# A change to a kernel

A Trainium2 kernel in raw Bass. Each change is traced through the code before it is run; then its result is given, and at the end why.

## The inputs

From the reference program:

~~~python
kernel_name = 'mk_gnn_ffn_d1_gnn_r32_7e50d7'
~~~

The reference program's inputs, by name, type and shape:

~~~text
x: float32 [3125, 256]
src: int32 [50000]
dst: int32 [50000]
L0_gnn_conv_weight: float32 [256, 256]
L0_gnn_conv_bias: float32 [256]
L0_gnn_self_weight: float32 [256, 256]
L0_gnn_bias: float32 [256]
L0_gnn_gamma: float32 [256]
L0_gnn_beta: float32 [256]
L0_ffn_gate_w: float32 [256, 8]
L0_ffn_gate_b: float32 [8]
L0_ffn_w1: float32 [8, 256, 1024]
L0_ffn_b1: float32 [8, 1024]
L0_ffn_w2: float32 [8, 1024, 256]
L0_ffn_b2: float32 [8, 256]
~~~

## The kernel

This version passes the check below. Parts that the changes do not touch are left out, as marked.

~~~python
from contextlib import ExitStack
from math import ceil
import concourse.bass as bass
from concourse import mybir
ALU = mybir.AluOpType
ACT = mybir.ActivationFunctionType
AX_X = mybir.AxisListType.X
F32 = mybir.dt.float32
F32R = mybir.dt.float32r
BF16 = mybir.dt.bfloat16
I32 = mybir.dt.int32
NT = 25
XG = 5
CN = 5
WIDE = 7
SEG = 4
AB = 4
HB = 4
EPS = 1e-5
ROUND = 12582912.0
PACK = 4096
NOWHERE = 1.0e6
FLT_MAX = 3.4028234663852886e38
CAPACITY_FACTOR = 1.25
INFINITE = 1.0e4
LAST_BANKS = (0, 1, 6, 7)
DIRECT = 15
OLD_HIGH = {15: [0], 16: [1], 17: [2], 24: [3]}
OLD_LOW = {17: [0], 18: [1], 19: [2], 24: [3]}
ONEHOTS = {15: (0, 0), 16: (0, 1), 20: (1, 0), 22: (1, 1)}
def gnn_then_moe(nc, x, src, dst, conv_w, conv_b, self_w, self_b, gamma, beta,
                 gate_w, gate_b, w1, b1, w2, b2, out):
    N, D = x.shape
    E = src.shape[0]
    NX, _, F = w1.shape
    NP = N // NT
    NCH = E // NP
    KD = D // 128
    KF = F // 128
    CAP = max(1, ceil(CAPACITY_FACTOR * N / NX))
    SLOTS = 512
    SP4 = ceil(CAP / 4)
    SC = 4 * SP4
    ROW = D + 4 + NX + D
    TOK, MEAN, RSTD, LGT, ROWX = 0, 1, 2, 4, 4 + NX
    SENT = ROWX + D
    GRP = 100
    ROWE = E // GRP
    BLK = 250
    NB = ROWE // BLK
    HALVES = ((0, KD * F), (KD * F, KD * F + KF * D))
    PAIRS = tuple((t, min(t + 2, NT)) for t in range(0, NT, 2))
    NU = len(PAIRS)
    GROUP_PAIRS = ((0, 1), (1, 3), (3, 5), (5, 7), (7, 9), (9, 11), (11, 13))
    ROUTES = tuple((PAIRS[a][0], PAIRS[z - 1][1]) for a, z in GROUP_PAIRS)
    BY_POOL = NT - 2
    TX = NT // XG
    CHUNKS = N // CN
    CPT = NP // CN
    CG = CHUNKS // NP
    SPAN = 128
    MIDR = NP // 2
    MIDW = CN // 2
    TOP = PACK - 1
    SEGS = ceil(CPT / SEG)
    LN2 = NP + 1
    WIDE_FROM = 6
    SHIFT_AT = 3
    LAG = 3
    NSPLIT, SSPLIT = 112, 112
    LO_AT = 32
# ... lines 72 to 75 left out
    def high_count(t):
        return high_order.index(t) + 1
    def low_count(t):
        return low_order.index(t) + 1
    def xw_bank(t):
        return (2, 3)[t % 2] if t <= DIRECT else (5, 4, 2, 3)[(t - DIRECT - 1) % 4]
# ... lines 82 to 84 left out
    table = nc.dram_tensor("message_table", (N, D), F32).ap()
    keys = nc.dram_tensor("edge_keys", (E,), F32).ap()
    slots = nc.dram_tensor("dispatched_rows", (NX * SLOTS, SENT), F32).ap()
    with ExitStack() as ctx:
        def sb(name, shape, dt=F32):
            return ctx.enter_context(nc.sbuf_tensor(name, shape, dt))
        def sem(name):
            return ctx.enter_context(nc.semaphore(name))
        FB = 4
# ... lines 94 to 99 left out
            def __init__(self, first, last):
                names = list(sizes)
                self.at = arena_at + sum(sizes[k] for k in names[:names.index(first)])
                self.end = arena_at + sum(sizes[k] for k in names[:names.index(last) + 1])
            def place(self, name, shape, dt=F32):
                size = 2 if dt == BF16 else 4
                for n in shape[1:]:
                    size *= n
                t = nc.alloc_sbuf_tensor_at(name, shape, dt, offset=self.at)
                self.at += ceil(size / 32) * 32
                assert self.at <= self.end, name
                return t
        XY = Part("xy", "xy").place("XY", [NP, NT, ROW])
        Y = XY[:, :, 0:D]
        X = XY[:, :, ROW - D:ROW]
        sent = XY[:, :, ROW - SENT:ROW]
        Z = Part("z", "z").place("Z", [NP, NT, D])
        YS = Part("y", "y").place("YS", [NP, NT, 2, D], F32R)
        p = Part("a", "a")
        A = [p.place(f"A{b}", [NP, NT, NP], F32R) for b in range(2)]
        p = Part("oh", "oh")
        OHR = [p.place(f"OHR{b}", [128, CPT, LN2], BF16) for b in range(2)]
        OHV = [p.place(f"OHV{b}", [128, CPT, LN2], BF16) for b in range(2)]
        last_dev = Part("oh", "oh").place("last_dev", [NP, NT - BY_POOL, 2, D])
        def dev_of(t):
            return dev[:, t % 2] if t < BY_POOL else last_dev[:, t - BY_POOL]
# ... lines 126 to 143 left out
        OHW = p.place("OHW", [128, CHUNKS, CN], BF16)
# ... lines 145 to 191 left out
        G = p.place("G", [SP4, 3, 4, SENT])
# ... lines 193 to 197 left out
        def w1_of(a):
            return a[:, 0:KD * F].rearrange("p (k f) -> p k f", k=KD)
        def w2_of(a):
            return a[:, KD * F:].rearrange("p (k d) -> p k d", k=KF)
        empty = sb("empty", [SP4, 1, SENT])
        ident = sb("ident", [128, 128])
        ident_bf = sb("ident_bf", [128, 128], BF16)
        ones = sb("ones", [NP, NP])
        ones_bf = sb("ones_bf", [128, NP], BF16)
        upper = sb("upper", [NP, NP], BF16)
        lane = sb("lane", [NP, NP])
        lane_r = sb("lane_r", [128, LN2], BF16)
        lane_v = sb("lane_v", [128, LN2], BF16)
        base = sb("base", [NP, CG])
        pack_base = sb("pack_base", [NP, CG])
        minus_top = sb("minus_top", [GRP, 1])
        tile0 = sb("tile0", [NP, NT])
        tokid = sb("tokid", [NP, NT])
        rank = sb("rank", [NP, NT, NX])
        eps = sb("eps", [128, 1])
        wg = sb("wg", [128, KD, NX])
        rows = sb("rows", [NP, 2, D])
        b1r = sb("b1r", [NX * KF + 2 * KD, 128])
        b1c = sb("b1c", [128, NX * KF + 2 * KD])
        bn = sb("bn", [128, 8, KD])
        b2x = sb("b2x", [LO_AT + NX, D], F32R)
        share = sb("share", [128, 128])
        gate_row = sb("gate_row", [NP, 1, NX])
        pick_b2 = sb("pick_b2", [LO_AT + NX, NX], F32R)
        within = sb("within", [NP, CG])
        first = sb("first", [NP, CG])
        first_i = sb("first_i", [NP, CG], I32)
        rT2 = sb("rT2", [128, CHUNKS, 2], BF16)
        vT2 = sb("vT2", [128, CHUNKS, 2], BF16)
        found = sb("found", [NP, 1])
        flag = sb("flag", [1, 1], I32)
        stats = sb("stats", [NP, NT, 6])
        mv = sb("mv", [NP, NT, 2])
        std = sb("std", [NP, NT])
        rstd = sb("rstd", [NP, NT])
        nmr = sb("nmr", [NP, NT])
        rstd1 = sb("rstd1", [NP, NT])
        sqdeg = sb("sqdeg", [NP, NT])
        sqdeg2 = sb("sqdeg2", [NP, NT])
        dinv = sb("dinv", [NP, NT])
        shift = sb("shift", [NP, D])
        bias = sb("bias", [NP, D])
        slot_i = sb("slot_i", [NP, NT], I32)
        tok_i = sb("tok_i", [SP4, 2, 4], I32)
        PS = ctx.enter_context(nc.psum_tensor("PS", [128, 8, 512], F32))
        H_BANKS = (0, 1)
        V_BANK, W_BANK, R_BANK, G_BANK = 4, 5, 6, 7
        P_BANKS = (4, 5)
        ZT_BANKS, X2_BANK, H2_BANK, LG_BANKS, CT_BANKS, S_BANK = (0, 1), 2, 3, (4, 5), (6, 7), 6
        W_AT, RV_AT, DEG_AT, BUILD_AT = 6, 9, 14, 17
        ROOTS = {2: 2, 9: 3, 14: 4}
        consts, ident_ready, search_consts = (sem(s) for s in ("consts", "ident_ready", "search_consts"))
        x_ld = [sem(f"x_ld{g}") for g in range(XG)]
        dst_ld, src_ld, wcs_ld, rows_ld, gate_ld, b1_ld, b2_ld = (
            sem(s) for s in ("dst_ld", "src_ld", "wcs_ld", "rows_ld", "gate_ld", "b1_ld", "b2_ld"))
        passed = sem("passed")
        pool_step = sem("pool_step")
        dve_step = sem("dve_step")
        past_ready, in_ready, dst_r_ready, blocks_summed, first_ready = (
            sem(s) for s in ("past_ready", "in_ready", "dst_r_ready", "blocks_summed", "first_ready"))
        key_ready, keys_stored, spans_gathered = (sem(s) for s in ("key_ready", "keys_stored", "spans_gathered"))
        w_split, v_split, w_turned, rv_turned, wT_ready, rT_ready, vT_ready = (
            sem(s) for s in ("w_split", "v_split", "w_turned", "rv_turned", "wT_ready", "rT_ready", "vT_ready"))
        ohw_ready, deg_counted, degsqrt, dinv_ready, nmr0_ready = (
            sem(s) for s in ("ohw_ready", "deg_counted", "degsqrt", "dinv_ready", "nmr0_ready"))
        found_ready, flag_ready = sem("found_ready"), sem("flag_ready")
        wcs_hi_ready, wcs_lo_ready = sem("wcs_hi_ready"), sem("wcs_lo_ready")
        b1_turned, b1_ready = sem("b1_turned"), sem("b1_ready")
        empties_stored = sem("empties_stored")
        var_ready, std_ready, rstd_ready, nmr_ready = (
            sem(s) for s in ("var_ready", "std_ready", "rstd_ready", "nmr_ready"))
        h_ready, xh_ready, h_turned, hT_hi_ready, hT_lo_ready, xw_done, xw_copied = (
            sem(s) for s in ("h_ready", "xh_ready", "h_turned", "hT_hi_ready", "hT_lo_ready", "xw_done", "xw_copied"))
        bias_ready, z_biased = sem("bias_ready"), sem("z_biased")
        y_hi_ready, y_lo_ready = sem("y_hi_ready"), sem("y_lo_ready")
        onehots, a_built, a_copied, own_added, p_done, z_half, z_done = (
            sem(s) for s in ("onehots", "a_built", "a_copied", "own_added", "p_done", "z_half", "z_done"))
        tile_summed, dev_ready, squared, acc_done, sums_done = (
            sem(s) for s in ("tile_summed", "dev_ready", "squared", "acc_done", "sums_done"))
        fx_ld, fx_deg_oh, fx_deg_mm, fx_deg, fx_sq, fx_step, fx_y, fx_stored = (
            sem(s) for s in ("fx_ld", "fx_deg_oh", "fx_deg_mm", "fx_deg", "fx_sq", "fx_step", "fx_y", "fx_stored"))
        fx_staged, fx_located, fx_gathered, fx_onehot, fx_mm, fx_added, fx_acc = (
            sem(s) for s in ("fx_staged", "fx_located", "fx_gathered", "fx_onehot", "fx_mm", "fx_added", "fx_acc"))
        bn_var, bn_std, bn_ready, z_turned, relu_ready, x2_turned, x2_ready = (
            sem(s) for s in ("bn_var", "bn_std", "bn_ready", "z_turned", "relu_ready", "x2_turned", "x2_ready"))
        out_init = sem("out_init")
        gate_centered, var2_ready, std2_ready, rstd2_ready, xT_turned, xT_ready, logits_done = (
            sem(s) for s in ("gate_centered", "var2_ready", "std2_ready", "rstd2_ready", "xT_turned", "xT_ready",
                             "logits_done"))
        picked, carried, counted, slots_ready, scattered = (
            sem(s) for s in ("picked", "carried", "counted", "slots_ready", "scattered"))
        raw_ld = [sem(f"raw_ld{half}") for half in range(2)]
        w_hi_ready, w_lo_ready = sem("w_hi_ready"), sem("w_lo_ready")
        r_ld = [sem(f"r_ld{b}") for b in range(3)]
        rows_normed = sem("rows_normed")
        r_turned, buf_hi_ready, buf_lo_ready, hid_done, hid_relu, hid_hi_ready, hid_lo_ready = (
            sem(s) for s in ("r_turned", "buf_hi_ready", "buf_lo_ready", "hid_done", "hid_relu", "hid_hi_ready",
                             "hid_lo_ready"))
        exped, probs_ready = sem("exped"), sem("probs_ready")
        ffn_done, y_copied, y_ready, finish_step = (
            sem(s) for s in ("ffn_done", "y_copied", "y_ready", "finish_step"))
        b2_zeroed, b2_hi_ready, b2_ready = sem("b2_zeroed"), sem("b2_hi_ready"), sem("b2_ready")
        placed = [sem(f"placed{b}") for b in range(2)]
        NCONST, NSEARCH = 12, 4
        block = ctx.enter_context(nc.Block())
        def one(n):
            return bass.ds(n, 1)
        def hold(eng, s, n):
            eng.wait_ge(s, n)
            eng.sem_inc(passed, 1)
        def past(n):
            return n + CREDIT
        def flat(a):
            return a.rearrange("p a d -> p (a d)")
        def seg_chunks(s):
            return range(s * SEG, min(CPT, (s + 1) * SEG))
        def split(count, at):
            return ((0, at), (at, count))
        def result(e, j):
            if e == NX - 1:
                return PS[0:SP4, LAST_BANKS[j], 0:D]
            return PS[0:SP4, 4 + 2 * (e % 2) + j // 2, j % 2 * D:(j % 2 + 1) * D]
        def count_bank(t, s):
            ring = (6, 7) if t == 0 else (0, 1, 2, 3) if t < WIDE_FROM else (0, 1, 2, 3, 6, 7)
            return ring[(SEGS * t + s) % len(ring)]
        count_banks = [count_bank(t, s) for t in range(NT) for s in range(SEGS)]
        def bank_free(n):
            return max([m + 1 for m in range(n) if count_banks[m] == count_banks[n]], default=0)
        def segments_before(t):
            if t == 0:
                return {8: (0, 1), 12: (2, 3), 16: (4, 5), 20: (6,)}
            if t + 1 < WIDE_FROM:
                return {0: (0, 1), 7: (2, 3), 14: (4, 5), 20: (6,)}
            return {0: (0, 1, 2), 11: (3, 4, 5, 6)}
        assert SEGS == 7
        @block.sync
        def _(sp):
            for c, (v, ready) in enumerate(((dst, dst_ld), (src, src_ld))):
                sp.dma_start(edges[:, c], v.rearrange("(p n) -> p n", p=GRP)).then_inc(ready, 16)
            xt = x.rearrange("(t p) d -> p t d", p=NP)
            def load_x(g):
                for a, z in split(NP, NSPLIT):
                    sp.dma_start(X[a:z, g * TX:(g + 1) * TX, :], xt[a:z, g * TX:(g + 1) * TX, :]).then_inc(x_ld[g], 16)
            for g in range(2):
                load_x(g)
            sp.wait_ge(key_ready, 1)
            sp.dma_start(keys.rearrange("(p n) -> p n", p=GRP), key[:]).then_inc(keys_stored, 16)
            for g in range(2, XG):
                load_x(g)
            for c, v in enumerate((conv_b, self_b)):
                sp.dma_start(rows[:, c], v.rearrange("(a d) -> a d", a=1).to_broadcast([NP, D])).then_inc(rows_ld, 16)
            sp.dma_start(wg[:], gate_w.rearrange("(k p) e -> p k e", p=128)).then_inc(gate_ld, 16)
            sp.dma_start(gate_row[:, 0], gate_b.rearrange("(a e) -> a e", a=1).to_broadcast([NP, NX])).then_inc(gate_ld, 16)
            sp.dma_start(b1r[0:NX * KF], b1.rearrange("e (f p) -> (e f) p", p=128)).then_inc(b1_ld, 16)
            for c, v in enumerate((gamma, beta)):
                at = NX * KF + KD * c
                sp.dma_start(b1r[at:at + KD], v.rearrange("(k p) -> k p", p=128)).then_inc(b1_ld, 16)
            sp.wait_ge(b2_zeroed, 1)
            for a in (0, LO_AT):
                sp.dma_start(b2raw[a:a + NX], b2).then_inc(b2_ld, 16)
            sp.wait_ge(consts, NCONST)
            sp.wait_ge(y_hi_ready, NT)
            for e in range(NX):
                rows_of = slots[e * SLOTS:e * SLOTS + SC, :].rearrange("(p j) c -> p j c", j=4)
                for a, z in split(SP4, SSPLIT):
                    sp.dma_start(rows_of[a:z], empty[a:z].to_broadcast([z - a, 4, SENT])).then_inc(empties_stored, 16)
            def weights(e, first=False):
                sources = (w1[one(e)].rearrange("a (k p) f -> p (a k) f", p=128),
                           w2[one(e)].rearrange("a (k p) d -> p (a k) d", p=128))
                for half, (place, source) in enumerate(zip((w1_of(raw), w2_of(raw)), sources)):
                    if not first:
                        sp.wait_ge(w_hi_ready, 2 * e - 1 + half)
                        sp.wait_ge(w_lo_ready, 2 * e - 1 + half)
                    sp.dma_start(place, source).then_inc(raw_ld[half], 16)
            def load_rows(e):
                rows_of = slots[bass.ds(e * SLOTS, SC), :].rearrange("(p j) c -> p j c", j=4)
                for a, z in split(SP4, SSPLIT):
                    sp.dma_start(G[a:z, e % 3], rows_of[a:z]).then_inc(r_ld[e % 3], 16)
            sp.wait_ge(sums_done, 1)
            weights(0, True)
            ot = out.rearrange("(t p) d -> p t d", p=NP)
            for (a_pair, z_pair), (t0, t1) in zip(GROUP_PAIRS, ROUTES):
                sp.wait_ge(x2_ready, z_pair)
                for a, z in split(NP, NSPLIT):
                    sp.dma_start(ot[a:z, t0:t1, :], X[a:z, t0:t1, :]).then_inc(out_init, 16)
            sp.wait_ge(scattered, 16 * NT)
            load_rows(0)
            weights(1)
            load_rows(1)
            load_rows(2)
            for e in range(2, NX):
# ... lines 394 to 401 left out
        def _(pool):
# ... lines 403 to 411 left out
            pool.memset(empty[:], 0.0).then_inc(pool_step, 1)
            pool.memset(ones[:], 1.0).then_inc(consts, 1)
            pool.memset(eps[:], EPS).then_inc(consts, 1)
            pool.wait_ge(pool_step, 4)
            pool.affine_select(out=ident[:], in_=ident[:], compare_op=ALU.not_equal, fill=1.0, base=0,
                               pattern=[[-1, 128]], channel_multiplier=1).then_inc(ident_ready, 1)
            pool.affine_select(out=ident_bf[:], in_=ident_bf[:], compare_op=ALU.not_equal, fill=1.0, base=0,
                               pattern=[[-1, 128]], channel_multiplier=1).then_inc(ident_ready, 1)
            pool.affine_select(out=upper[:], in_=upper[:], compare_op=ALU.is_ge, fill=0.0, base=0,
                               pattern=[[1, NP]], channel_multiplier=-1).then_inc(consts, 1)
            pool.iota(lane_r[:], [[1, LN2]], base=-MIDR, channel_multiplier=0,
                      allow_small_or_imprecise_dtypes=True).then_inc(consts, 1)
            pool.memset(lane_v[:], 0.0).then_inc(pool_step, 1)
            pool.wait_ge(pool_step, 5)
            pool.iota(lane_v[:, 0:NP], [[WIDE * PACK, NT], [PACK, CN]], base=-MIDW * PACK, channel_multiplier=0,
                      allow_small_or_imprecise_dtypes=True).then_inc(consts, 1)
            pool.iota(lane[:], [[1, NP]], base=0, channel_multiplier=0,
                      allow_small_or_imprecise_dtypes=True).then_inc(consts, 1)
            pool.iota(tile0[:], [[NP, NT]], base=0, channel_multiplier=0,
                      allow_small_or_imprecise_dtypes=True).then_inc(consts, 1)
            pool.iota(tokid[:], [[NP, NT]], base=0, channel_multiplier=1,
                      allow_small_or_imprecise_dtypes=True).then_inc(consts, 1)
            pool.iota(rank[:], [[0, NT], [-SLOTS, NX]], base=NX * SLOTS, channel_multiplier=0,
                      allow_small_or_imprecise_dtypes=True).then_inc(consts, 1)
            pool.memset(empty[:, :, TOK], NOWHERE).then_inc(consts, 1)
            pool.memset(b2raw[:], 0.0).then_inc(b2_zeroed, 1)
            pool.memset(share[:], 1.0 / D).then_inc(consts, 1)
            pool.wait_ge(ident_ready, 1)
            pool.tensor_tensor(pick_b2[:], ident[0:LO_AT + NX, 0:NX], ident[0:LO_AT + NX, LO_AT:LO_AT + NX],
                               ALU.add).then_inc(consts, 1)
            def layernorm(t):
                if t % TX == 0:
                    pool.wait_ge(rstd_ready, t // TX + 1)
                if t >= HB:
                    pool.wait_ge(h_turned, t - HB + 1)
                pool.tensor_scalar(h[:, t % HB], X[:, t, :], mv[:, t, 0:1], rstd[:, t:t + 1],
                                   ALU.subtract, ALU.mult).then_inc(h_ready, 1)
            pool.wait_ge(first_ready, 1)
            pool.wait_ge(keys_stored, 16)
            for g in range(CG):
                pool.indirect_dma_start(
                    out=kg[:, g, :], out_offset=None, in_=keys.rearrange("(a n) -> a n", a=1),
                    in_offset=bass.IndirectOffsetOnAxis(ap=first_i[:, g:g + 1], axis=1)).then_inc(spans_gathered, 16)
            for t in range(TX, NT):
                layernorm(t)
            pool.wait_ge(bias_ready, 1)
            def add_bias(g):
                if g == 0:
                    pool.wait_ge(xw_copied, NT)
                piece = Z[:, g * TX:(g + 1) * TX, :]
                pool.tensor_tensor(piece, piece, bias[:].unsqueeze(1).to_broadcast([NP, TX, D]),
                                   ALU.add).then_inc(z_biased, 1)
            def add_own(t):
                pool.wait_ge(a_copied, SEGS * (t + 1))
                own = A[(t + 1) % 2][:, t, :]
                pool.tensor_tensor(own, own.bitcast(F32), ident[0:NP, 0:NP], ALU.add).then_inc(own_added, 1)
            def accumulate(t):
                pool.wait_ge(squared, t + 1)
                pool.wait_ge(acc_done, t + 1)
                pool.tensor_tensor(acc[:], acc[:], dev[:, t % 2], ALU.add).then_inc(acc_done, 1)
            for t in range(NT):
                add_own(t)
                if t == 0:
                    pool.wait_ge(onehots, 3)
                if t < XG:
                    add_bias(t)
                if t == 0:
                    pool.memset(acc[:], 0.0).then_inc(acc_done, 1)
                if t >= LAG + 1:
                    accumulate(t - LAG - 1)
            for t in range(NT - LAG - 1, BY_POOL):
                accumulate(t)
            pool.wait_ge(flag_ready, 1)
            late = pool.value_load(flag[0:1, 0:1], min_val=0, max_val=E)
            with pool.If(late > 0):
                pool.wait_ge(z_done, NT)
                for c, v in enumerate((dst, src)):
                    pool.dma_start(fx_i[:, c], v.rearrange("(p c) -> p c", p=NP)).then_inc(fx_ld, 16)
                pool.wait_ge(fx_y, 1)
                pool.dma_start(table.rearrange("(t p) d -> p t d", p=NP), Y).then_inc(fx_stored, 16)
                pool.wait_ge(fx_stored, 16)
                with pool.Fori(0, NCH) as c:
                    hold(pool, fx_staged, c + 1)
                    pool.indirect_dma_start(
                        out=fx_G[:], out_offset=None, in_=table,
                        in_offset=bass.IndirectOffsetOnAxis(ap=fx_idx[:, 0:1], axis=0)).then_inc(fx_gathered, 16)
            for n, (t0, t1) in enumerate(ROUTES):
                pool.wait_ge(slots_ready, n + 1)
                for t in range(t0, t1):
                    if t == 0:
                        pool.wait_ge(empties_stored, 32 * NX)
                    pool.indirect_dma_start(
                        out=slots, out_offset=bass.IndirectOffsetOnAxis(ap=slot_i[:, t:t + 1], axis=0),
                        in_=sent[:, t, :], in_offset=None,
                        bounds_check=NX * SLOTS - 1, oob_is_err=False).then_inc(scattered, 16)
            pool.wait_ge(out_init, 32 * len(ROUTES))
            for e in range(NX):
                for j in range(4):
                    pool.wait_ge(y_ready, 4 * e + j + 1)
                    pool.indirect_dma_start(
                        out=out, out_offset=bass.IndirectOffsetOnAxis(ap=tok_i[:, e % 2, j:j + 1], axis=0),
                        in_=yb[:, e % 2, j, :], in_offset=None,
                        bounds_check=N - 1, oob_is_err=False).then_inc(placed[e % 2], 16)
        @block.scalar
        def _(act):
            for k in range(KD):
                act.dma_start(wcs[:, k, 0:D], conv_w[k * 128:(k + 1) * 128, :]).then_inc(wcs_ld, 16)
                act.dma_start(wcs[:, k, D:2 * D], self_w[k * 128:(k + 1) * 128, :]).then_inc(wcs_ld, 16)
            act.wait_ge(search_consts, NSEARCH)
            act.wait_ge(dst_ld, 16)
            act.activation(dst_r[:], edges[:, 0], ACT.Identity, bias=minus_top[:]).then_inc(dst_r_ready, 1)
            act.wait_ge(wcs_ld, 16 * 2 * KD)
            act.activation(wcs_hi[:], wcs[:], ACT.Copy).then_inc(wcs_hi_ready, 1)
            act.wait_ge(consts, NCONST)
            def root(g):
                act.wait_ge(var_ready, g + 1)
                act.activation(std[:, g * TX:(g + 1) * TX], mv[:, g * TX:(g + 1) * TX, 1], ACT.Sqrt,
                               bias=eps[0:NP, 0:1]).then_inc(std_ready, 1)
            def layernorm(t):
                if t >= HB:
                    act.wait_ge(h_turned, t - HB + 1)
                act.activation(h[:, t % HB], X[:, t, :], ACT.Identity, bias=nmr[:, t:t + 1],
                               scale=rstd[:, t:t + 1]).then_inc(h_ready, 1)
            def copy_hT(t):
                act.wait_ge(h_turned, t + 1)
                if t >= 2:
                    act.wait_ge(xw_done, t - 1)
                act.activation(hT_hi[:, t % 2], PS[:, H_BANKS[t % 2], 0:KD * NP].rearrange("p (k n) -> p k n", k=KD),
                               ACT.Copy).then_inc(hT_hi_ready, 1)
            def copy_xw(t):
                act.wait_ge(xw_done, t + 1)
                if t < DIRECT:
                    act.activation(Y[:, t, :], PS[0:NP, xw_bank(t), 0:D], ACT.Copy)
                else:
                    if t == DIRECT:
                        act.wait_ge(dinv_ready, 1)
                    act.activation(YS[:, t, 0, :], PS[0:NP, xw_bank(t), 0:D], ACT.Copy,
                                   scale=dinv[:, t:t + 1]).then_inc(y_hi_ready, 1)
                act.activation(Z[:, t, :], PS[0:NP, xw_bank(t), D:2 * D], ACT.Copy).then_inc(xw_copied, 1)
            def pairs(out, bank, col, n):
                return act.activation(out, PS[:, bank, col:col + n].unsqueeze(2).to_broadcast([128, n, 2]), ACT.Copy)
            def high_messages(t):
                act.activation(YS[:, t, 0, :], Y[:, t, :], ACT.Copy, scale=dinv[:, t:t + 1]).then_inc(y_hi_ready, 1)
            root(0)
            act.wait_ge(nmr0_ready, 1)
            for t in range(HB):
                layernorm(t)
            copy_hT(0)
            layernorm(HB)
            root(1)
            def copy_counts(t, s):
                act.wait_ge(a_built, SEGS * t + s + 1)
                if s == 0 and t >= 2:
                    act.wait_ge(p_done, t - 1)
                c = seg_chunks(s)
                n = len(c)
                act.activation(
                    A[(t + 1) % 2][:, :, c[0] * CN:(c[0] + n) * CN].rearrange("p q (c w) -> p c q w", w=CN),
                    PS[0:NP, count_bank(t, s), 0:n * NP].rearrange("p (c q w) -> p c q w", q=NT, w=CN),
                    ACT.Copy).then_inc(a_copied, 1)
            for t in range(NT):
                if t + 1 < NT:
                    copy_hT(t + 1)
                copy_xw(t)
                if t in ROOTS:
                    root(ROOTS[t])
                if t == W_AT + 1:
                    act.wait_ge(w_turned, 1)
                    act.activation(wT[:, 0:4 * NP], PS[:, W_BANK, 0:4 * NP], ACT.Copy)
                    act.activation(wT[:, 4 * NP:], PS[:, G_BANK, 0:NP], ACT.Copy).then_inc(wT_ready, 1)
                if t == RV_AT + 1:
                    act.wait_ge(rv_turned, 1)
                    pairs(rT2[:, 0:4 * NP], R_BANK, 0, 4 * NP)
                    pairs(rT2[:, 4 * NP:], G_BANK, NP, NP).then_inc(rT_ready, 1)
                if t == RV_AT + 2:
                    pairs(vT2[:, 0:4 * NP], V_BANK, 0, 4 * NP)
                    pairs(vT2[:, 4 * NP:], G_BANK, 2 * NP, NP).then_inc(vT_ready, 1)
                if t == W_AT + 2:
                    act.wait_ge(b2_ld, 32)
                    act.activation(b2x[:], b2raw[:], ACT.Copy).then_inc(b2_hi_ready, 1)
                if t == DEG_AT:
                    act.wait_ge(deg_counted, 1)
                    act.activation(sqdeg[:], PS[0:NP, W_BANK, 0:NT], ACT.Sqrt, bias=ones[:, 0:1]).then_inc(degsqrt, 1)
                for q in OLD_HIGH.get(t, []):
                    high_messages(q)
                if 0 <= t - BUILD_AT - 1 < SEGS:
                    copy_counts(0, t - BUILD_AT - 1)
            for q in high_order[high_order.index(NT - 1) + 1 + len(OLD_HIGH[NT - 1]):]:
                high_messages(q)
            def square(t):
                act.wait_ge(dev_ready, t + 1)
                act.activation(dev_of(t)[:, 1], dev_of(t)[:, 0], ACT.Square).then_inc(squared, 1)
# ... lines 604 to 619 left out
            def high_part(e, half):
                a, z = HALVES[half]
                act.wait_ge(raw_ld[half], 16 * (e + 1))
                if e >= 2:
                    act.wait_ge(ffn_done, 4 * (e - 1))
                act.activation(w_hi[e % 2][:, a:z], raw[:, a:z], ACT.Copy).then_inc(w_hi_ready, 1)
# ... lines 626 to 628 left out
            def relu(u):
                t0, t1 = PAIRS[u]
                n = t1 - t0
                act.wait_ge(z_turned, u + 1)
                if u >= 2:
                    act.wait_ge(x2_turned, u - 1)
                turned = PS[:, ZT_BANKS[u % 2], 0:n * KD * NP].rearrange("p (i k n) -> p i k n", i=n, k=KD)
                for k in range(KD):
                    ins = act.activation(rT[:, u % 2, 0:n, k], turned[:, :, k], ACT.Relu, bias=bn[:, 7, k:k + 1],
                                         scale=bn[:, 5, k:k + 1])
                ins.then_inc(relu_ready, 1)
            def root2(u):
                t0, t1 = PAIRS[u]
                act.wait_ge(var2_ready, u + 1)
                act.activation(std[:, t0:t1], sent[:, t0:t1, RSTD], ACT.Sqrt, bias=eps[0:NP, 0:1]).then_inc(std2_ready, 1)
            def copy_xT(u):
                n = PAIRS[u][1] - PAIRS[u][0]
                act.wait_ge(xT_turned, u + 1)
                if u >= 2:
                    act.wait_ge(logits_done, u - 1)
                act.activation(xT[:, u % 2, 0:n], PS[:, H2_BANK, 0:n * KD * NP]
                               .rearrange("p (i k n) -> p i k n", i=n, k=KD), ACT.Copy).then_inc(xT_ready, 1)
# ... lines 651 to 661 left out
            def high_rows(e):
                for k in range(KD):
                    act.wait_ge(r_turned, KD * e + k + 1)
                    act.activation(buf_hi[:, k], PS[:, k, 0:SC], ACT.Copy).then_inc(buf_hi_ready, 1)
# ... lines 666 to 680 left out
            def take_result(e, j):
                act.activation(yb[:, e % 2, j], result(e, j), ACT.Copy,
                               scale=prb[:, e % 2, j:j + 1]).then_inc(y_copied, 1)
            def exponentials(e):
                act.wait_ge(r_ld[e % 3], 32 * (e // 3 + 1))
                act.activation(e8[:, e % 2], G[:, e % 3, :, LGT:LGT + NX], ACT.Exp).then_inc(exped, 1)
            def ready_to_take(e):
                act.wait_ge(probs_ready, e + 1)
                if e >= 2:
                    act.wait_ge(placed[e % 2], 64 * (e // 2))
            high_rows(0)
            act.wait_ge(scattered, 16 * NT)
            act.wait_ge(out_init, 32 * len(ROUTES))
            for e in range(NX):
# ... lines 695 to 710 left out
        def _(pe):
# ... lines 712 to 727 left out
            def turn_h(t):
                pe.wait_ge(h_ready, t + 1)
                if t >= 2:
                    pe.wait_ge(hT_lo_ready, t - 1)
                for c in range(KD):
                    mm = pe.transpose(PS[:, H_BANKS[t % 2], c * NP:(c + 1) * NP], h[:, t % HB, c * 128:(c + 1) * 128], idn)
                mm.then_inc(h_turned, 1)
# ... lines 735 to 752 left out
            def turn_plane(bank, col, plane):
                for g in range(CG - 1):
                    pe.matmul(PS[:, bank, g * NP:(g + 1) * NP], plane[:, g], ident_bf[0:NP, 0:NP], start=True, stop=True)
                return pe.matmul(PS[:, G_BANK, col:col + NP], plane[:, CG - 1], ident_bf[0:NP, 0:NP], start=True, stop=True)
# ... lines 757 to 844 left out
            def keep_clock(bank, n):
                for _ in range(n):
                    pe.matmul(PS[0:NP, bank, 0:4 * NP].rearrange("p (c n) -> p c n", c=4), upper[:],
                              upper[:].unsqueeze(1).to_broadcast([NP, 4, NP]), start=True, stop=True)
            def turn_z(u):
                if u >= 2:
                    pe.wait_ge(relu_ready, u - 1)
                t0, t1 = PAIRS[u]
                for t in range(t0, t1):
                    for k in range(KD):
                        c = (t - t0) * KD + k
                        mm = pe.transpose(PS[:, ZT_BANKS[u % 2], c * NP:(c + 1) * NP], Y[:, t, k * 128:(k + 1) * 128], idn)
                mm.then_inc(z_turned, 1)
            def column_sums(source, c, first=False):
                for k in range(KD):
                    mm = pe.matmul(PS[:, S_BANK, c * KD + k:c * KD + k + 1], source[:, c, k * 128:(k + 1) * 128],
                                   ones[:, 0:1], start=(first and k == 0), stop=False, skip_group_check=True)
                return mm
# ... lines 863 to 880 left out
            def turn_back(u):
                pe.wait_ge(relu_ready, u + 1)
                if u >= 1:
                    pe.wait_ge(x2_ready, u)
                for i in range(PAIRS[u][1] - PAIRS[u][0]):
                    for k in range(KD):
                        mm = pe.transpose(PS[0:NP, X2_BANK, i * D + k * 128:i * D + (k + 1) * 128], rT[:, u % 2, i, k],
                                          ident[:])
                mm.then_inc(x2_turned, 1)
            def turn_x2(u):
                t0, t1 = PAIRS[u]
                if u >= 1:
                    pe.wait_ge(xT_ready, u)
                keep_clock(H2_BANK, 2)
                pe.wait_ge(x2_ready, u + 1)
                for t in range(t0, t1):
                    for k in range(KD):
                        c = (t - t0) * KD + k
                        mm = pe.transpose(PS[:, H2_BANK, c * NP:(c + 1) * NP], X[:, t, k * 128:(k + 1) * 128], idn)
                mm.then_inc(xT_turned, 1)
# ... lines 901 to 915 left out
                def counts(t):
                    return PS[0:NP, bank, (t - t0) * NX:(t1 - t0) * NX].rearrange("p (t e) -> p t e", e=NX)
                def add(row, after, start=False, stop=False):
                    return pe.matmul(counts(after), ones_bf[0:NP], row.unsqueeze(1).to_broadcast([NP, t1 - after, NX]),
                                     start=start, stop=stop, skip_group_check=True)
# ... lines 921 to 942 left out
            def turn_rows(e):
                for k in range(KD):
                    for j in range(4):
                        if k == 0:
                            pe.wait_ge(rows_normed, 4 * e + j + 1)
                        mm = pe.transpose(PS[:, k, j * SP4:(j + 1) * SP4], normed[:, j, k * 128:(k + 1) * 128],
                                          ident[0:SP4, 0:SP4])
                    mm.then_inc(r_turned, 1)
# ... lines 951 to 967 left out
            def bias_row(e, j):
                pe.matmul(result(e, j), pick_b2[:, e:e + 1].to_broadcast([LO_AT + NX, SP4]), b2x[:],
                          start=(e == NX - 1 or j % 2 == 0), stop=False, skip_group_check=True)
            def add_hidden(e, j, f):
                cols = slice(j * SP4, (j + 1) * SP4)
                h, l = w2_of(w_hi[e % 2]), w2_of(w_lo[e % 2])
                o = result(e, j)
                pe.matmul(o, hid_hi[:, f, cols], h[:, f], start=False, stop=False, skip_group_check=True)
                pe.matmul(o, hid_hi[:, f, cols], l[:, f], start=False, stop=False, skip_group_check=True)
                return pe.matmul(o, hid_lo[:, f, cols], h[:, f], start=False, stop=(f == KF - 1), skip_group_check=True)
            def results_ready(e):
                pe.wait_ge(w_hi_ready, 2 * e + 2)
                pe.wait_ge(w_lo_ready, 2 * e + 2)
                if e >= 2:
                    pe.wait_ge(y_copied, 4 * (e - 1))
            pe.wait_ge(xT_ready, NU)
            pe.wait_ge(scattered, 16 * NT)
            keep_clock(H2_BANK, 14)
            turn_rows(0)
# ... lines 987 to 1007 left out
        def _(dve):
            done = [0]
            def link(ins):
                done[0] += 1
                ins.then_inc(dve_step, 1)
                dve.wait_ge(dve_step, done[0])
            def layer_stats(g, ready):
                for t in range(g * TX, (g + 1) * TX):
                    ins = dve.bn_stats(stats[:, t], X[:, t, :])
                link(ins)
                for t in range(g * TX, (g + 1) * TX):
                    ins = dve.bn_aggr(mv[:, t], stats[:, t])
                ins.then_inc(ready, 1)
            def layer_rstd(g, root):
                dve.wait_ge(root, g + 1)
                return dve.reciprocal(rstd[:, g * TX:(g + 1) * TX], std[:, g * TX:(g + 1) * TX])
            def norms(g):
                dve.wait_ge(x_ld[g], 32)
                layer_stats(g, var_ready)
            def low_hT(t):
                dve.wait_ge(hT_hi_ready, t + 1)
                if t >= 2:
                    dve.wait_ge(xw_done, t - 1)
                dve.tensor_tensor(hT_lo[:, t % 2], PS[:, H_BANKS[t % 2], 0:KD * NP].rearrange("p (k n) -> p k n", k=KD),
                                  hT_hi[:, t % 2].bitcast(F32), ALU.subtract).then_inc(hT_lo_ready, 1)
            def rstd_of(g):
                layer_rstd(g, std_ready).then_inc(rstd_ready, 1)
# ... lines 1035 to 1060 left out
            link(layer_rstd(0, std_ready))
            dve.sem_inc(rstd_ready, 1)
            dve.scalar_tensor_tensor(out=nmr[:, 0:TX], in0=mv[:, 0:TX, 0], scalar=-1.0, in1=rstd[:, 0:TX], op0=ALU.mult,
                                     op1=ALU.mult).then_inc(nmr0_ready, 1)
# ... lines 1065 to 1080 left out
            link(dve.tensor_scalar(kw_bf[:], kt[:], (ROUND + MIDW) * PACK, None, ALU.subtract))
            dve.sem_inc(w_split, 1)
            low_hT(6)
            link(dve.scalar_tensor_tensor(out=ks[:], in0=kt[:], scalar=ROUND * PACK, in1=ku[:], op0=ALU.subtract,
# ... lines 1085 to 1120 left out
            def onehot_tile(t):
                if t >= 2:
                    dve.wait_ge(a_built, SEGS * (t - 1))
                for half in range(2):
                    ins = onehot_half(t, half)
                ins.then_inc(onehots, 1)
            def onehot_half(t, half):
                oh, numbers, lanes = ((OHR, rT2, lane_r), (OHV, vT2, lane_v))[half]
                return dve.tensor_tensor(
                    oh[t % 2][:].rearrange("e c (l u) -> e c l u", u=2),
                    numbers[:, t * CPT:(t + 1) * CPT, :].unsqueeze(2).to_broadcast([128, CPT, LN2 // 2, 2]),
                    lanes[:].rearrange("e (l u) -> e l u", u=2).unsqueeze(1).to_broadcast([128, CPT, LN2 // 2, 2]),
                    ALU.is_equal)
            def low_messages(t):
                dve.wait_ge(y_hi_ready, high_count(t))
                dve.scalar_tensor_tensor(out=YS[:, t, 1, :], in0=Y[:, t, :], scalar=dinv[:, t:t + 1],
                                         in1=YS[:, t, 0, :].bitcast(F32), op0=ALU.mult,
                                         op1=ALU.subtract).then_inc(y_lo_ready, 1)
            def low_direct(t):
                dve.wait_ge(xw_copied, t + 1)
                dve.scalar_tensor_tensor(out=YS[:, t, 1, :], in0=PS[0:NP, xw_bank(t), 0:D], scalar=dinv[:, t:t + 1],
                                         in1=YS[:, t, 0, :].bitcast(F32), op0=ALU.mult,
                                         op1=ALU.subtract).then_inc(y_lo_ready, 1)
# ... lines 1144 to 1159 left out
            def finish_tile(t):
                dve.wait_ge(p_done, t + 1)
                if t % TX == 0:
                    dve.wait_ge(z_biased, t // TX + 1)
                p = PS[0:NP, P_BANKS[t % 2], 0:2 * D]
                dve.scalar_tensor_tensor(out=Y[:, t, :], in0=p[:, 0:D], scalar=dinv[:, t:t + 1],
                                         in1=Z[:, t, :], op0=ALU.mult, op1=ALU.add).then_inc(z_half, 1)
                dve.wait_ge(z_half, t + 1)
                dve.scalar_tensor_tensor(out=Y[:, t, :], in0=p[:, D:2 * D], scalar=dinv[:, t:t + 1],
                                         in1=Y[:, t, :], op0=ALU.mult, op1=ALU.add).then_inc(z_done, 1)
            def deviate(t):
                if 2 <= t < BY_POOL:
                    dve.wait_ge(acc_done, t)
                dve.wait_ge(z_done, t + 1)
                dve.tensor_tensor(dev_of(t)[:, 0], Y[:, t, :], shift[:], ALU.subtract).then_inc(dev_ready, 1)
            def add_normed(t):
                dve.tensor_scalar(X[:, t, :], X[:, t, :], rstd1[:, t:t + 1], nmr[:, t:t + 1], ALU.mult,
                                  ALU.add).then_inc(xh_ready, 1)
# ... lines 1178 to 1204 left out
            with dve.If(late > 0):
                steps = 0
                def settle(ins):
                    nonlocal steps
                    steps += 1
                    ins.then_inc(fx_step, 1)
                    dve.wait_ge(fx_step, steps)
# ... lines 1212 to 1231 left out
                settle(dve.tensor_tensor(Y, Y, sqdeg[:].unsqueeze(2).to_broadcast([NP, NT, D]), ALU.mult))
                dve.sem_inc(fx_y, 1)
                for t in range(NT):
                    ins = dve.scalar_tensor_tensor(out=Z[:, t, :], in0=Y[:, t, :], scalar=dinv[:, t:t + 1],
# ... lines 1236 to 1253 left out
                    settle(dve.tensor_tensor(dev[:, 0, 0], Z[:, t, :], shift[:], ALU.subtract))
                    settle(dve.tensor_tensor(dev[:, 0, 1], dev[:, 0, 0], dev[:, 0, 0], ALU.mult))
                    settle(dve.tensor_tensor(acc[:], acc[:], dev[:, 0], ALU.add))
                settle(dve.memset(last_dev[:], 0.0))
                dve.sem_inc(fx_acc, 1)
            dve.wait_ge(xh_ready, NT)
            dve.wait_ge(sums_done, 1)
            dve.wait_ge(b1_ready, 1)
            offset, square, var, root, inverse, scale, mean, lift = (bn[:, c] for c in range(8))
            gains, lifts = (b1c[:, NX * KF + KD * c:NX * KF + KD * (c + 1)] for c in range(2))
            link(dve.tensor_scalar(offset, PS[:, S_BANK, 0:KD], 1.0 / N, None, ALU.mult))
            dve.tensor_tensor(mean, PS[:, S_BANK, 2 * KD:3 * KD], offset, ALU.add)
            link(dve.tensor_tensor(square, offset, offset, ALU.mult))
            dve.scalar_tensor_tensor(out=var, in0=PS[:, S_BANK, KD:2 * KD], scalar=1.0 / N, in1=square,
                                     op0=ALU.mult, op1=ALU.subtract).then_inc(bn_var, 1)
            dve.wait_ge(bn_std, 1)
            link(dve.reciprocal(inverse, root))
            link(dve.tensor_tensor(scale, inverse, gains, ALU.mult))
            link(dve.tensor_tensor(mean, mean, scale, ALU.mult))
            dve.tensor_tensor(lift, lifts, mean, ALU.subtract).then_inc(bn_ready, 1)
            def residual(u):
                t0, t1 = PAIRS[u]
                dve.wait_ge(x2_turned, u + 1)
                dve.tensor_tensor(X[:, t0:t1, :], PS[0:NP, X2_BANK, 0:(t1 - t0) * D].rearrange("p (t d) -> p t d", d=D),
                                  X[:, t0:t1, :], ALU.add).then_inc(x2_ready, 1)
                dve.wait_ge(x2_ready, u + 1)
                for t in range(t0, t1):
                    ins = dve.bn_stats(stats[:, t], X[:, t, :])
                link(ins)
                for t in range(t0, t1):
                    ins = dve.bn_aggr(sent[:, t, MEAN:MEAN + 2], stats[:, t])
                ins.then_inc(var2_ready, 1)
            def layer_norms(u):
                t0, t1 = PAIRS[u]
                dve.wait_ge(std2_ready, u + 1)
                dve.reciprocal(sent[:, t0:t1, RSTD], std[:, t0:t1]).then_inc(rstd2_ready, 1)
            def low_part(e, half):
                a, z = HALVES[half]
                dve.wait_ge(w_hi_ready, 2 * e + half + 1)
                dve.tensor_tensor(w_lo[e % 2][:, a:z], raw[:, a:z], w_hi[e % 2][:, a:z].bitcast(F32),
                                  ALU.subtract).then_inc(w_lo_ready, 1)
            def choose(n):
                t0, t1 = ROUTES[n]
                best, chosen = v25[:, 0, t0:t1], v25[:, 1, t0:t1]
                def wide(a):
                    return a.unsqueeze(2).to_broadcast([NP, t1 - t0, NX])
                logit = PS[0:NP, LG_BANKS[n % 2], 0:(t1 - t0) * NX].rearrange("p (t e) -> p t e", e=NX)
                below, work = sent[:, t0:t1, LGT:LGT + NX], lg[:, t0:t1]
                dve.wait_ge(logits_done, GROUP_PAIRS[n][1])
                dve.wait_ge(rstd2_ready, GROUP_PAIRS[n][1])
                link(dve.tensor_tensor(work, logit, wide(sent[:, t0:t1, RSTD]), ALU.mult))
                link(dve.tensor_tensor(work, work, gate_row[:].to_broadcast([NP, t1 - t0, NX]), ALU.add))
                link(dve.tensor_reduce(best, work, AX_X, ALU.max))
                link(dve.tensor_tensor(below, work, wide(best), ALU.subtract))
                link(dve.scalar_tensor_tensor(out=work, in0=below, scalar=0.0, in1=rank[:, t0:t1], op0=ALU.is_equal,
                                              op1=ALU.mult))
                link(dve.tensor_reduce(chosen, work, AX_X, ALU.max))
                dve.tensor_tensor(pick[:, t0:t1], work, wide(chosen), ALU.is_equal).then_inc(picked, 1)
            def total(n):
                if n + 1 == len(ROUTES):
                    return
                t0, t1 = ROUTES[n]
                dve.wait_ge(picked, n + 1)
                picks = pick[:, t0:t1].rearrange("p t e -> p e t")
                if n == 0:
                    link(dve.tensor_reduce(taken[:], picks, AX_X, ALU.add))
                    dve.tensor_copy(carry[:, 0], taken[:]).then_inc(carried, 1)
                else:
                    link(dve.tensor_reduce(taken[:], picks, AX_X, ALU.add))
                    dve.wait_ge(carried, n)
                    dve.tensor_tensor(carry[:, n % 2], taken[:], carry[:, (n - 1) % 2], ALU.add).then_inc(carried, 1)
            def place(n):
                t0, t1 = ROUTES[n]
                chosen, place, lost = (v25[:, c, t0:t1] for c in range(1, 4))
                work = lg[:, t0:t1]
                counts = PS[0:NP, CT_BANKS[n % 2], 0:(t1 - t0) * NX].rearrange("p (t e) -> p t e", e=NX)
                dve.wait_ge(picked, n + 1)
                dve.wait_ge(counted, n + 1)
                link(dve.tensor_tensor(work, counts, pick[:, t0:t1], ALU.mult))
                link(dve.tensor_reduce(place, work, AX_X, ALU.add))
                dve.tensor_scalar(lost, place, float(CAP), NOWHERE, ALU.is_gt, ALU.mult)
                link(dve.scalar_tensor_tensor(out=place, in0=place, scalar=float(NX * SLOTS - 1), in1=chosen,
                                              op0=ALU.add, op1=ALU.subtract))
                dve.tensor_tensor(slot_i[:, t0:t1], place, lost, ALU.add).then_inc(slots_ready, 1)
            for i in range(NU + 2):
                if i < NU:
                    residual(i)
                groups = [n for n, (a, z) in enumerate(GROUP_PAIRS) if i == z + 1]
                for n in groups:
                    choose(n)
                if i < NU:
                    layer_norms(i)
                for n in groups:
                    place(n)
                    total(n)
            for half in range(2):
                low_part(0, half)
            def norm_rows(e, j0, j1):
                dve.wait_ge(r_ld[e % 3], 32 * (e // 3 + 1))
                if e >= 1:
                    dve.wait_ge(r_turned, KD * e)
                for j in range(j0, j1):
                    dve.tensor_scalar(normed[:, j], G[:, e % 3, j, ROWX:], G[:, e % 3, j, MEAN:MEAN + 1],
                                      G[:, e % 3, j, RSTD:RSTD + 1], ALU.subtract, ALU.mult).then_inc(rows_normed, 1)
            def low_rows(e):
                for k in range(KD):
                    dve.wait_ge(buf_hi_ready, KD * e + k + 1)
                    dve.tensor_tensor(buf_lo[:, k], PS[:, k, 0:SC], buf_hi[:, k].bitcast(F32),
                                      ALU.subtract).then_inc(buf_lo_ready, 1)
            def low_hidden(e, f):
                dve.wait_ge(hid_hi_ready, KF * e + f + 1)
                dve.tensor_tensor(hid_lo[:, f], hid[:, f % 2], hid_hi[:, f].bitcast(F32),
                                  ALU.subtract).then_inc(hid_lo_ready, 1)
            finished = [0]
            def then(ins):
                finished[0] += 1
                ins.then_inc(finish_step, 1)
                dve.wait_ge(finish_step, finished[0])
            def tokens(e):
                dve.wait_ge(r_ld[e % 3], 32 * (e // 3 + 1))
                if e >= 2:
                    dve.wait_ge(placed[e % 2], 64 * (e // 2))
                then(dve.tensor_copy(tok_i[:, e % 2], G[:, e % 3, :, TOK]))
            def probabilities(e):
                dve.wait_ge(exped, e + 1)
                then(dve.tensor_reduce(sum8[:, e % 2], e8[:, e % 2], AX_X, ALU.add))
                dve.reciprocal(prb[:, e % 2], sum8[:, e % 2]).then_inc(probs_ready, 1)
            def take_result(e, j):
                then(dve.tensor_scalar(yb[:, e % 2, j], result(e, j), prb[:, e % 2, j:j + 1], None, ALU.mult))
                dve.sem_inc(y_copied, 1)
            def beyond(e, j0, j1):
                y = yb[:, e % 2, j0:j1].rearrange("p j d -> p (j d)")
                fa, fb = fin_a[:, j0 * D:j1 * D], fin_b[:, j0 * D:j1 * D]
                then(dve.tensor_scalar(fa, y, FLT_MAX, None, ALU.is_le))
                then(dve.scalar_tensor_tensor(out=fb, in0=y, scalar=-FLT_MAX, in1=fa, op0=ALU.is_ge, op1=ALU.subtract))
                then(dve.tensor_scalar(fb, fb, INFINITE, None, ALU.mult))
            def finite(e, j0, j1):
                y = yb[:, e % 2, j0:j1].rearrange("p j d -> p (j d)")
                fa, fb = fin_a[:, j0 * D:j1 * D], fin_b[:, j0 * D:j1 * D]
                then(dve.scalar_tensor_tensor(out=fa.bitcast(I32), in0=y, scalar=-FLT_MAX, in1=fa,
                                              op0=ALU.is_ge, op1=ALU.mult))
                then(dve.copy_predicated(fb, fa.bitcast(I32), y))
                dve.tensor_tensor(yb[:, e % 2, j0:j1], fb.rearrange("p (j d) -> p j d", d=D),
                                  G[:, e % 3, j0:j1, ROWX:], ALU.add).then_inc(y_ready, j1 - j0)
            def finish(e, j0, j1):
                dve.wait_ge(y_copied, 4 * e + j1)
                beyond(e, j0, j1)
                finite(e, j0, j1)
            NORM_AT = ((0, 1), (4, 5))
            norm_rows(0, 0, 4)
            low_rows(0)
            for e in range(NX - 1):
                for f in range(KF):
                    low_hidden(e, f)
                    if f in NORM_AT[e == 0]:
                        j = 2 * NORM_AT[e == 0].index(f)
                        norm_rows(e + 1, j, j + 2)
                    if e >= 1 and f == KF // 2 - 1:
                        low_part(e, 1)
                    if e >= 1 and f == KF // 2:
                        probabilities(e - 1)
                low_rows(e + 1)
                low_part(e + 1, 0)
                if e >= 1:
                    tokens(e - 1)
                    finish(e - 1, 0, 4)
            e = NX - 1
            for f in range(KF):
                low_hidden(e, f)
                if f == 0:
                    probabilities(e - 1)
                    tokens(e - 1)
                    dve.wait_ge(probs_ready, e)
                    dve.wait_ge(ffn_done, 4 * e)
                elif f == KF // 2 - 1:
                    low_part(e, 1)
                elif f in (1, 5):
                    take_result(e - 1, f // 4)
                    beyond(e - 1, f // 4, f // 4 + 1)
                elif f in (2, 6):
                    finite(e - 1, f // 4, f // 4 + 1)
            probabilities(e)
            tokens(e)
            for j in range(2, 4):
                take_result(e - 1, j)
                beyond(e - 1, j, j + 1)
                finite(e - 1, j, j + 1)
            for j in range(4):
                finish(e, j, j + 1)
INPUTS = ["x", "src", "dst", "L0_gnn_conv_weight", "L0_gnn_conv_bias", "L0_gnn_self_weight", "L0_gnn_bias",
          "L0_gnn_gamma", "L0_gnn_beta", "L0_ffn_gate_w", "L0_ffn_gate_b", "L0_ffn_w1", "L0_ffn_b1",
          "L0_ffn_w2", "L0_ffn_b2"]
def kernel(**inputs):
# ... lines 1447 to 1451 left out
    for name in INPUTS:
        a = np.ascontiguousarray(inputs[name])
        arrays[f"in_{name}"] = a
        args.append(nc.dram_tensor(f"in_{name}", a.shape, mybir.dt.from_np(a.dtype), kind="ExternalInput").ap())
    shape = arrays["in_x"].shape
    args.append(nc.dram_tensor("out", shape, F32, kind="ExternalOutput").ap())
# ... lines 1458 to 1461 left out
~~~

## The check

Each version is built for the chip and then run in the instruction-level simulator with its race detector on. The run must end, and the outputs must be finite and agree with the reference within bounds. A version can fail by a data race, a semaphore race, a deadlock, NaN or inf, wrong values, a read of memory that it has not written, or a refusal by the build. The simulator fills memory that was never written with NaN and refuses most reads of bytes that still belong to an earlier tile. The race detector takes semaphore waits and drains, with what follows from them, as order. Queue order serves between TensorE's matmuls and transposes, except in the row-tile case below; on another engine it does not order a compute instruction's write after an earlier compute instruction's read, whatever the distance. It also counts as data races, when nothing orders them, two engines on one PSUM bank and 32-partition quadrant, reads included; two matmuls from different row tiles of one tiling mode into one bank and quadrant; and two Pool instructions in which different Q7 cores both read or both write the same 16 partitions, the cores being counted from each operand's start partition. A wait on an engine's compute instruction covers its earlier compute instructions. Most reads of SBUF or PSUM bytes last written under another tensor's name are refused, padding included.

## Change 1, to the kernel above

~~~diff
--- before.py
+++ after.py
@@ -295,6 +295,7 @@
         w_hi_ready, w_lo_ready = sem("w_hi_ready"), sem("w_lo_ready")
         r_ld = [sem(f"r_ld{b}") for b in range(3)]
         rows_normed = sem("rows_normed")
+        all_sent = sem("all_sent")
         r_turned, buf_hi_ready, buf_lo_ready, hid_done, hid_relu, hid_hi_ready, hid_lo_ready = (
             sem(s) for s in ("r_turned", "buf_hi_ready", "buf_lo_ready", "hid_done", "hid_relu", "hid_hi_ready",
                              "hid_lo_ready"))
@@ -504,6 +505,7 @@
                         out=slots, out_offset=bass.IndirectOffsetOnAxis(ap=slot_i[:, t:t + 1], axis=0),
                         in_=sent[:, t, :], in_offset=None,
                         bounds_check=NX * SLOTS - 1, oob_is_err=False).then_inc(scattered, 16)
+            pool.sem_inc(all_sent, 1)
             pool.wait_ge(out_init, 32 * len(ROUTES))
             for e in range(NX):
                 for j in range(4):
@@ -1346,6 +1348,7 @@
                 for n in groups:
                     place(n)
                     total(n)
+            dve.wait_ge(all_sent, 1)
             for half in range(2):
                 low_part(0, half)
             def norm_rows(e, j0, j1):
~~~

### Trace

1. Hunks in order.
   - Hunk one allocates a semaphore, `all_sent = sem("all_sent")`, beside `rows_normed`.
   - Hunk two adds `pool.sem_inc(all_sent, 1)` on the Pool queue, after the ROUTES scatter loop and before `pool.wait_ge(out_init, 32 * len(ROUTES))`.
   - Hunk three adds `dve.wait_ge(all_sent, 1)` on the Vector queue, after the `for i in range(NU + 2)` loop and before `low_part(0, half)`.
   - No buffer, bank, shape or index changes, and no existing wait goes away.

2. Is there room for one more semaphore? Adding up the printed allocations:
   - Up to `flag_ready` there are 40, up to `xw_copied` 56, up to `sums_done` 72, and up to `fx_acc` 87.
   - Up to `scattered` there are 107, and up to `placed` 133. The new one makes 134.
   - The Trainium skill's overview gives 256 hardware semaphores per NeuronCore. The left-out lines around the allocations define buffers and helpers for the most part, and the margin is above one hundred.
   - The name is new among the printed ones, so nothing is shadowed.

3. Are the new instructions legal for their engines? `hold` already calls `eng.sem_inc(passed, 1)` with `eng` = `pool`, and `dve.wait_ge` is used throughout. The increment stands outside `with pool.If(late > 0):`, at the indentation of the `for n` loop. It therefore executes exactly once whichever branch is taken, so the count reaches 1 on both paths.

4. Can the Vector wait be met, or does it close a cycle? The Pool reaches the increment after `pool.wait_ge(slots_ready, n + 1)` for n = 0..6.
   - `slots_ready` comes from `place(n)`, called when `i == z + 1`.
   - NT = 25 gives NU = 13 pairs, so i runs 0..14.
   - First group: z = 1, placed at i = 2. Middle group n = 3: z = 7, placed at i = 8. Last group n = 6: z = 13, placed at i = 14, the last trip.
   - All seven increments are therefore issued by the Vector engine before its new wait. None sits behind it.

5. What else does the Pool need before the increment? At t = 0 it waits `empties_stored` for `32 * NX`.
   - The SP loop issues NX times two DMAs of 16 each, which is exactly that sum.
   - SP issues them after `b2_zeroed`, `consts` and `y_hi_ready` NT. All of that precedes `sp.wait_ge(sums_done, 1)`, far ahead of anything that uses `w_lo_ready`.
   - `flag_ready`, `squared` and `acc_done` belong to the graph phase, and so do the `fx_*` waits in the late branch. The Vector side of that branch, ending in `dve.sem_inc(fx_acc, 1)`, stands before the residual loop.

6. Could ACT, PE or SP need `low_part(0)` before the scatters can be issued? `low_part(0)` already stood after the whole residual loop. Every `residual`, `choose` and `place` had to finish being issued without it.
   - The scatters depend only on those and on step 5.
   - In the printed lines `w_lo_ready` is read in SP's `weights(1)`, which comes after `sp.wait_ge(scattered, 16 * NT)`, and in PE's `results_ready`.
   - `weights(0, True)` waits for neither weight semaphore. No edge runs from `low_part(0)` back to the Pool loop.

7. Does the increment promise more than it gives? `pool.sem_inc` follows the issue of the last indirect DMA. It does not follow that DMA's landing, and the Trainium skill says a DMA's data is known to have landed only at its completion semaphore's full count. So `all_sent` = 1 does not mean the rows are in `slots`.
   - The question is whether any access relies on it for that. The instructions after the wait are `low_part(0, 0)` and `low_part(0, 1)`, which read `raw` and `w_hi[0]` and write `w_lo[0]`.
   - They keep `dve.wait_ge(w_hi_ready, 2 * e + half + 1)`, that is 1 and 2.
   - The row reads keep `r_ld`, whose loads SP issues only after `scattered` reaches 16 * 25 = 400. ACT and PE keep their own `scattered` waits. The weak meaning harms nobody.

8. Can different increments meet the wait? There is one increment of 1 in all, one waiter with threshold 1, and no clear. Only that increment satisfies it.

9. Do the neighbours on each engine suffer? On Pool, the next wait is on `out_init`, which SP raises from `x2_ready` counts produced in the residual loop; nothing there depends on the Vector continuing. On Vector, the wait only delays; every cross-engine access afterwards keeps its own semaphore. If `w_lo` shares storage in the left-out lines, starting later takes no order away.

10. The remaining places show no fault: one more ordering edge, Pool issue to Vector, and it is acyclic. The riskiest spot is the wait standing behind `place(6)`. It is closed by `groups = [n for n, (a, z) in enumerate(GROUP_PAIRS) if i == z + 1]`, with i reaching 14 before the wait. The forecast is that the version runs to its end with unchanged values, at worst a little later.

Verdict before the run: it passes the check (chance of passing: 96 in 100).

### Result

The version passed the check.

## Why change 1 passed

A near version failed with a semaphore race:

~~~text
SemaphoreRace: DVE (I-7015) waits for semaphore $206 scattered >= 368, which can be met by Pool (I-520) (incremented it to 16), Pool (I-523) (incremented it to 32), Pool (I-527) (incremented it to 48), Pool (I-530) (incremented it to 64), Pool (I-533) (incremented it to 80), Pool (I-536) (incremented it to 96), Pool (I-540) (incremented it to 112), Pool (I-543) (incremented it to 128), Pool (I-546) (incremented it to 144), Pool (I-549) (incremented it to 160), Pool (I-553) (incremented it to 176), Pool (I-556) (incremented it to 192), Pool (I-559) (incremented it to 208), Pool (I-562) (incremented it to 224), Pool (I-566) (incremented it to 240), Pool (I-569) (incremented it to 256), Pool (I [cut]
~~~

From that version to this one:

~~~diff
--- before.py
+++ after.py
@@ -296,4 +296,5 @@
         r_ld = [sem(f"r_ld{b}") for b in range(3)]
         rows_normed = sem("rows_normed")
+        all_sent = sem("all_sent")
         r_turned, buf_hi_ready, buf_lo_ready, hid_done, hid_relu, hid_hi_ready, hid_lo_ready = (
             sem(s) for s in ("r_turned", "buf_hi_ready", "buf_lo_ready", "hid_done", "hid_relu", "hid_hi_ready",
@@ -505,4 +506,5 @@
                         in_=sent[:, t, :], in_offset=None,
                         bounds_check=NX * SLOTS - 1, oob_is_err=False).then_inc(scattered, 16)
+            pool.sem_inc(all_sent, 1)
             pool.wait_ge(out_init, 32 * len(ROUTES))
             for e in range(NX):
@@ -1347,5 +1349,5 @@
                     place(n)
                     total(n)
-            dve.wait_ge(scattered, 16 * (NT - 2))
+            dve.wait_ge(all_sent, 1)
             for half in range(2):
                 low_part(0, half)
~~~

The change could most easily have broken at what the Vector engine waits for. Here `dve.wait_ge(all_sent, 1)` has one increment, `pool.sem_inc(all_sent, 1)`, outside the `If` and the scatter loop, and no printed clear. Only that instruction can meet it.

The near version waited there with `dve.wait_ge(scattered, 16 * (NT - 2))`, 16 × 23 = 368, while 25 indirect DMAs each add 16, for 400 in all. The message names `scattered >= 368` and a long list of Pool increments that can meet it. Those DMAs share one semaphore and complete unordered, so any 23 of them, or parts of all 25, can reach 368. The passing waits on `16 * NT` need every increment.

The basis of the deciding rule is in the Trainium skill, and the message fits it: an intermediate value of a semaphore shared by DMAs in flight together does not say which data landed.

There is no deadlock: `place(6)` runs at i = 14, the last trip of `range(NU + 2)`, so all seven `slots_ready` increments are issued before the wait. `all_sent` does not show that rows landed, but `low_part(0, half)` touches `raw`, `w_hi[0]` and `w_lo[0]`, under `w_hi_ready`. Row loads still follow `scattered` at 400.

On a chip. No chip run of this version is shown, and a pass in the simulator leaves that open.

The trace in hindsight. The forecast was right. Step 8 decided it, with step 4 ruling out a deadlock and step 7 showing that nothing relies on the rows having landed.

Step 2 is likely false in "the margin is above one hundred". The count of 134 is right, but the message gives `scattered`, the 107th, number $206. If numbers run on consecutively, the first is $100 and the 134th $233, leaving 22 up to 255. The conclusion that it fits stands, and the build settles it.

Steps 2, 6 and 9 rested partly on left-out lines, for allocations, ACT and PE waits and `w_lo` storage; the pass settles those doubts for the simulator.

To carry over. When a wait is added on a semaphore that several DMAs raise, check that each increment its threshold does not count is ordered after the wait or after the increments that it counts; for a wait on a separate marker, check that only the intended increment can meet it, that it cannot close a cycle, and that nothing takes issue for landing.
